# A change to a kernel

A Trainium2 kernel in raw Bass. Each change is traced through the code before it is run; then its result is given, and at the end why.

## The inputs

The reference program's inputs, by name, type and shape:

~~~text
x: float32 [32, 32, 128]
itok_B_0_63: int32 [32]
L0_cond_W: float32 [64, 128, 128]
L0_cond_b: float32 [64, 128]
L0_ffn_router_weight: float32 [8, 128]
L0_ffn_router_bias: float32 [8]
L0_ffn_gate_up_proj: float32 [8, 512, 128]
L0_ffn_gate_up_proj_bias: float32 [8, 512]
L0_ffn_down_proj: float32 [8, 128, 256]
L0_ffn_down_proj_bias: float32 [8, 128]
~~~

## The kernel

This version passes the check below.

~~~python
import concourse.bass as bass
from concourse import mybir
from contextlib import ExitStack
F32 = mybir.dt.float32
F32R = mybir.dt.float32r
BF16 = mybir.dt.bfloat16
I32 = mybir.dt.int32
ALU = mybir.AluOpType
ACT = mybir.ActivationFunctionType
AX_X = mybir.AxisListType.X
P = 128
ALPHA = 1.702
LIMIT = 7.0
TOP_K = 4
WARM_UP = 12
PE_AHEAD = 2
ACT_AHEAD = 1
def adaln_moe_ffn_kernel(
    nc: bass.Bass,
    x_t: bass.AP,
    cat_ids: bass.AP,
    cond_w: bass.AP,
    params: bass.AP,
    gate_up_w: bass.AP,
    down_w: bass.AP,
    out_t: bass.AP,
):
    D, N = x_t.shape
    C = cond_w.shape[0]
    B = cat_ids.shape[1]
    S = N // B
    E = gate_up_w.shape[0]
    I2 = gate_up_w.shape[2]
    KT = I2 // 2 // P
    J = 2 * KT
    HALF = 512
    NH = N // HALF
    BH = HALF // S
    T = N // P
    TH = T // NH
    Q = NH * KT
    QUARTER = HALF // 2
    QUARTERS = N // QUARTER
    BQ = QUARTER // S
    SHARE = [{"sp": 4, "act": 2, "pool": 2}, {"sp": 2, "act": 2, "pool": 4},
             {"sp": 4, "act": 0, "pool": 4}, {"sp": 4, "act": 0, "pool": 4}]
    QUEUES = ("sp", "act", "pool")
    PIECES = [(0, HALF), (HALF, QUARTER), (HALF + QUARTER, QUARTER)]
    GROUPS = 2
    assert D == P and N == NH * HALF and NH == 2 and KT == 2 and E % 2 == 0 and E >= 6 and QUARTERS == len(SHARE)
    def of(e, times, plus=0):
        if isinstance(e, int):
            return times * e + plus
        k, c = e
        return k * (2 * times) + (times * c + plus)
    def after(e, more):
        return e + more if isinstance(e, int) else (e[0], e[1] + more)
    with ExitStack() as ctx:
        def sb(name, shape, dt=F32):
            return ctx.enter_context(nc.sbuf_tensor(name, shape, dt))
        def pb(name, shape):
            return ctx.enter_context(nc.psum_tensor(name, shape, F32))
        def sem(name):
            return ctx.enter_context(nc.semaphore(name))
        y = sb("y", [P, N])
        w_sel = sb("w_sel", [P, B, D])
        cat_bc = sb("cat_bc", [C, B], I32)
        cat_f = sb("cat_f", [C, B])
        onehot = sb("onehot", [C, B])
        prm = sb("prm", [P, params.shape[1]])
        idle = sb("idle", [P, HALF], BF16)
        act_bias = sb("act_bias", [P, E, J])
        bias_now = sb("bias_now", [P, 2, J])
        h = sb("h", [P, N])
        h_hi = sb("h_hi", [P, N], F32R)
        h_lo = sb("h_lo", [P, N], F32R)
        gu_raw = sb("gu_raw", [P, 2, I2])
        gu_hi = [sb(f"gu_hi{i}", [P, I2], F32R) for i in range(2)]
        gu_lo = [sb(f"gu_lo{i}", [P, I2], F32R) for i in range(2)]
        dn = [sb(f"dn{i}", [P, KT * D]) for i in range(2)]
        dn_hi = [sb(f"dn_hi{i}", [P, D], F32R) for i in range(2)]
        dn_lo = [sb(f"dn_lo{i}", [P, D], F32R) for i in range(2)]
        gate = sb("gate", [P, 2, HALF])
        up = sb("up", [P, 2, HALF])
        z = sb("z", [P, 2, Q, HALF])
        z_hi = [sb(f"z_hi{half}", [P, HALF], F32R) for half in range(NH)]
        z_lo = [sb(f"z_lo{half}", [P, HALF], F32R) for half in range(NH)]
        scaled = sb("scaled", [P, NH, HALF])
        lg = sb("lg", [P, NH, TH, E])
        gap = sb("gap", [P, TH, E, E])
        before = sb("before", [P, TH, E, E])
        rank = sb("rank", [P, TH, E])
        top = sb("top", [P, TH])
        shifted = sb("shifted", [P, NH, TH, E])
        minus_one = sb("minus_one", [P, 1])
        table_probe = sb("table_probe", [P, 1])
        silu_s = sb("silu_s", [P, NH, TH, E])
        rest = sb("rest", [P, TH, E])
        inv_rest = sb("inv_rest", [P, TH, E])
        expd = sb("expd", [P, TH, E])
        kept = sb("kept", [P, TH, E])
        denom = sb("denom", [P, TH])
        rdenom = sb("rdenom", [P, TH])
        comb = sb("comb", [P, NH, TH, E])
        comb_t = sb("comb_t", [E, N])
        comb_bc = sb("comb_bc", [P, E, N])
        gate_ps = pb("gate_ps", [P, 2, HALF])
        up_ps = pb("up_ps", [P, 2, HALF])
        down_ps = pb("down_ps", [P, NH, HALF])
        misc_ps = pb("misc_ps", [P, 2, HALF])
        lg_ps = misc_ps[:, 0, 0:TH * E].rearrange("p (t e) -> p t e", e=E)
        cuts = [0]
        for width in (E, E * J, E, E, D, P, E * E, 1):
            cuts.append(cuts[-1] + width)
        router_w, gub, dnb, rb, cond_b, ident, least_gap, row_no = (
            prm[:, a:b] for a, b in zip(cuts, cuts[1:]))
        gub = gub.rearrange("p (e j) -> p e j", j=J)
        cond_b = cond_b[0:C, :]
        least_gap = least_gap.rearrange("p (e j) -> p e j", e=E)
        row_no = row_no[0:C, :]
        x_loaded = [sem(f"x_loaded{i}") for i in range(NH)]
        w_loaded = [sem(f"w_loaded{i}") for i in range(QUARTERS * GROUPS)]
        w_loaded_pool = [sem(f"w_loaded_pool{i}") for i in range(QUARTERS * GROUPS)]
        prm_loaded = sem("prm_loaded")
        cat_loaded = sem("cat_loaded")
        gu_loaded = [sem(f"gu_loaded{i}") for i in range(2)]
        dn_loaded = [sem(f"dn_loaded{i}") for i in range(2)]
        comb_loaded = [[sem(f"comb_loaded{half}_{i}") for i in range(2)] for half in range(NH)]
        out_stored = sem("out_stored")
        idle_ready = sem("idle_ready")
        minus_one_ready = sem("minus_one_ready")
        onehot_ready = sem("onehot_ready")
        biases_ready = sem("biases_ready")
        hps_ready = sem("hps_ready")
        hi_ready = sem("hi_ready")
        lo_ready = sem("lo_ready")
        logits_ready = sem("logits_ready")
        shifted_ready = sem("shifted_ready")
        silu_ready = sem("silu_ready")
        rank_ready = sem("rank_ready")
        comb_ready = sem("comb_ready")
        combt_ready = sem("combt_ready")
        combt_copied = sem("combt_copied")
        bias_placed = sem("bias_placed")
        w_hi_ready = sem("w_hi_ready")
        w_lo_ready = sem("w_lo_ready")
        dn_hi_ready = sem("dn_hi_ready")
        dn_lo_ready = sem("dn_lo_ready")
        z_hi_ready = sem("z_hi_ready")
        z_lo_ready = sem("z_lo_ready")
        gate_ready = sem("gate_ready")
        up_ready = sem("up_ready")
        gate_done = sem("gate_done")
        up_done = sem("up_done")
        up_clamped = sem("up_clamped")
        z_done = sem("z_done")
        down_step = sem("down_step")
        down_read = [sem(f"down_read{half}") for half in range(NH)]
        y_added = sem("y_added")
        pool_added = sem("pool_added")
        dve_step = sem("dve_step")
        block = ctx.enter_context(nc.Block())
        def batches(t, queue, g):
            first = t * BQ + sum(SHARE[t][other] for other in QUEUES[:QUEUES.index(queue)])
            count = SHARE[t][queue] // GROUPS
            return range(first + g * count, first + (g + 1) * count)
        def id_registers(engine, queue):
            return [[engine.alloc_register(f"{queue}_id{t}_{i}") for i in range(SHARE[t][queue])]
                    for t in range(QUARTERS)]
        def load_ids(engine, regs, t, queue):
            first, count = batches(t, queue, 0)[0], SHARE[t][queue]
            for i in range(0, count, 4):
                engine.load(regs[t][i:i + 4], cat_ids[0:1, first + i:first + min(i + 4, count)])
        def gather(engine, regs, t, queue, loaded):
            for g in range(GROUPS):
                for b in batches(t, queue, g):
                    c = engine.snap(regs[t][b - batches(t, queue, 0)[0]], min_val=0, max_val=C - 1)
                    engine.dma_start(w_sel[:, b:b + 1, :],
                                     cond_w[bass.ds(c, 1), :, :].rearrange("c d k -> d c k")
                                     ).then_inc(loaded[t * GROUPS + g], 16)
        def load_down(engine, e, slot):
            engine.dma_start(dn[slot][:, :], down_w[bass.ds(of(e, 1), 1), :, :].rearrange("e p n -> p (e n)")
                             ).then_inc(dn_loaded[slot], 16)
        def add(engine, half, first=0, count=HALF):
            cols = slice(half * HALF + first, half * HALF + first + count)
            return engine.tensor_tensor(y[:, cols], y[:, cols], scaled[:, half, first:first + count], ALU.add)
        def store(engine, piece):
            first, count = PIECES[piece]
            if piece == 0:
                engine.wait_ge(pool_added, 3)
            else:
                engine.wait_ge(y_added, NH * (E - 2) + piece)
            engine.dma_start(out_t[:, first:first + count], y[:, first:first + count]).then_inc(out_stored, 16)
        @block.sync
        def _(sp):
            regs = id_registers(sp, "sp")
            def load_gate_up(e, slot):
                sp.dma_start(gu_raw[:, slot, :],
                             gate_up_w[bass.ds(of(e, 1), 1), :, :].rearrange("e d j -> d (e j)")
                             ).then_inc(gu_loaded[slot], 16)
            def load_comb(e, half):
                sl = slice(half * HALF, (half + 1) * HALF)
                sp.dma_start(comb_bc[:, e, sl], comb_t[e:e + 1, sl].unsqueeze(1).to_broadcast([1, P, HALF])
                             ).then_inc(comb_loaded[half][e % 2], 16)
            sp.dma_start(prm[:, :], params).then_inc(prm_loaded, 16)
            load_ids(sp, regs, 0, "sp")
            load_ids(sp, regs, 1, "sp")
            gather(sp, regs, 0, "sp", w_loaded)
            load_gate_up(0, 0)
            gather(sp, regs, 1, "sp", w_loaded)
            load_ids(sp, regs, 2, "sp")
            load_ids(sp, regs, 3, "sp")
            gather(sp, regs, 2, "sp", w_loaded)
            gather(sp, regs, 3, "sp", w_loaded)
            load_gate_up(1, 1)
            load_down(sp, 0, 0)
            load_down(sp, 1, 1)
            def reload_gate_up(e):
                sp.wait_ge(w_lo_ready, e - 1)
                load_gate_up(e, e % 2)
            reload_gate_up(2)
            reload_gate_up(3)
            for half in range(NH):
                sp.wait_ge(combt_copied, half + 1)
                load_comb(0, half)
                load_comb(1, half)
            reload_gate_up(4)
            for e in range(2, E):
                for half in range(NH):
                    sp.wait_ge(comb_loaded[half][e % 2], 16 * (e // 2))
                    load_comb(e, half)
            for e in range(5, E):
                reload_gate_up(e)
            store(sp, 0)
            store(sp, 2)
            sp.wait_ge(out_stored, 16 * len(PIECES))
        def split_hi(act, e, slot):
            act.wait_ge(gu_loaded[slot], of(e, 8, 16 - 8 * slot))
            nc.scalar.copy(gu_hi[slot][:, :], gu_raw[:, slot, :]).then_inc(w_hi_ready, 1)
            nc.scalar.copy(bias_now[:, slot, :], act_bias[:, bass.ds(of(e, 1), 1), :].rearrange("p e j -> p (e j)")
                           ).then_inc(bias_placed, 1)
        @block.scalar
        def _(act):
            regs = id_registers(act, "act")
            act.dma_start(y[:, 0:HALF], x_t[:, 0:HALF]).then_inc(x_loaded[0], 16)
            load_ids(act, regs, 0, "act")
            gather(act, regs, 0, "act", w_loaded)
            load_ids(act, regs, 1, "act")
            gather(act, regs, 1, "act", w_loaded)
            act.wait_ge(minus_one_ready, 1)
            nc.scalar.activation(table_probe[:, :], minus_one[:, :], ACT.Silu)
            act.dma_start(y[:, HALF:N], x_t[:, HALF:N]).then_inc(x_loaded[1], 16)
            def copy_h(t):
                sl = slice(t * QUARTER, (t + 1) * QUARTER)
                act.wait_ge(hps_ready, t + 1)
                nc.scalar.copy(h_hi[:, sl], down_ps[:, t % 2, 0:QUARTER]).then_inc(hi_ready, 1)
                nc.scalar.copy(h[:, sl], down_ps[:, t % 2, 0:QUARTER]).then_inc(down_read[t % 2], 1)
            def down_upper(e, slot):
                act.wait_ge(dn_loaded[slot], of(e, 8, 16 - 8 * slot))
                nc.scalar.copy(dn_hi[slot][:, :], dn[slot][:, (KT - 1) * D:KT * D]).then_inc(dn_hi_ready, 1)
            def z_upper(e, slot, half):
                q = half * KT + KT - 1
                act.wait_ge(z_done, of(e, Q, q + 1))
                if e != 0:
                    act.wait_ge(down_step, of(e, Q, q + 1 - Q))
                nc.scalar.copy(z_hi[half][:, :], z[:, slot, q, :]).then_inc(z_hi_ready, 1)
            def router_silu(half):
                act.wait_ge(shifted_ready, half + 1)
                nc.scalar.activation(silu_s[:, half], shifted[:, half], ACT.Silu, bias=minus_one[:, 0:1]
                                     ).then_inc(silu_ready, 1)
            def copy_comb(half):
                act.wait_ge(combt_ready, half + 1)
                nc.scalar.copy(comb_t[:, half * HALF:(half + 1) * HALF], misc_ps[0:E, 1 - half, :]
                               ).then_inc(combt_copied, 1)
            def gate_of(e, slot, q):
                if q == 0:
                    act.wait_ge(bias_placed, of(e, 1, 1))
                act.wait_ge(gate_ready, of(e, Q, q + 1))
                if e != 0 or q >= 2:
                    act.wait_ge(z_done, of(e, Q, q - 1))
                nc.scalar.activation(gate[:, q % 2, :], gate_ps[:, q % 2, :], ACT.Silu,
                                     bias=bias_now[:, slot, q % KT:q % KT + 1], scale=ALPHA).then_inc(gate_done, 1)
            def up_of(e, slot, q):
                act.wait_ge(up_ready, of(e, Q, q + 1))
                nc.scalar.activation(up[:, q % 2, :], up_ps[:, q % 2, :], ACT.Identity,
                                     bias=bias_now[:, slot, KT + q % KT:KT + q % KT + 1], scale=1.0 / ALPHA).then_inc(up_done, 1)
            def pair(e, slot, q):
                gate_of(e, slot, q)
                up_of(e, slot, q)
            act.wait_ge(biases_ready, 2)
            split_hi(act, 0, 0)
            copy_h(0)
            copy_h(1)
            pair(0, 0, 0)
            pair(0, 0, 1)
            router_silu(0)
            split_hi(act, 1, 1)
            copy_h(2)
            copy_h(3)
            copy_comb(0)
            pair(0, 0, 2)
            router_silu(1)
            pair(0, 0, 3)
            down_upper(0, 0)
            def pairs(e, slot, qs):
                for q in qs:
                    pair(e, slot, q)
                    if q == 1:
                        split_hi(act, after(e, 1), 1 - slot)
                        z_upper(after(e, -1), 1 - slot, 1)
                    if q == 3:
                        z_upper(e, slot, 0)
                    if q == 0:
                        act.wait_ge(down_step, of(e, Q, -Q))
                        load_down(act, e, slot)
                    if q == 2:
                        down_upper(e, slot)
            copy_comb(1)
            for q in range(ACT_AHEAD):
                pair(1, 1, q)
            with act.Fori(0, E // 2 - 1) as k:
                for slot in (1, 0):
                    e = (k, 2 - slot)
                    pairs(e, slot, range(ACT_AHEAD, Q))
                    pairs(after(e, 1), 1 - slot, range(ACT_AHEAD))
            for q in range(ACT_AHEAD, Q):
                pair(E - 1, 1, q)
            store(act, 1)
        @block.vector
        def _(dve):
            steps = [0]
            def link(ins):
                steps[0] += 1
                ins.then_inc(dve_step, 1)
                dve.wait_ge(dve_step, steps[0])
            def bc(ap):
                return ap.unsqueeze(2).to_broadcast([P, TH, E])
            nc.vector.memset(idle[:, :], 0.0).then_inc(idle_ready, 1)
            nc.vector.memset(minus_one[:, :], -1.0).then_inc(minus_one_ready, 1)
            dve.wait_ge(cat_loaded, 16)
            link(nc.vector.tensor_copy(cat_f[:, :], cat_bc[:, :]))
            dve.wait_ge(prm_loaded, 16)
            nc.vector.tensor_scalar(onehot[:, :], cat_f[:, :], row_no, None, ALU.is_equal).then_inc(onehot_ready, 1)
            nc.vector.tensor_scalar(act_bias[:, :, 0:KT], gub[:, :, 0:KT], ALPHA, None, ALU.mult).then_inc(biases_ready, 1)
            nc.vector.tensor_scalar(act_bias[:, :, KT:J], gub[:, :, KT:J], 1.0, 1.0 / ALPHA, ALU.add, ALU.mult).then_inc(biases_ready, 1)
            def split_lo(e, slot):
                dve.wait_ge(w_hi_ready, of(e, 1, 1))
                nc.vector.tensor_tensor(gu_lo[slot][:, :], gu_raw[:, slot, :], gu_hi[slot][:, :].bitcast(F32),
                                        ALU.subtract).then_inc(w_lo_ready, 1)
            def h_rest(t):
                sl = slice(t * QUARTER, (t + 1) * QUARTER)
                dve.wait_ge(hi_ready, t + 1)
                dve.wait_ge(down_read[t % 2], t // 2 + 1)
                nc.vector.tensor_tensor(h_lo[:, sl], h[:, sl], h_hi[:, sl].bitcast(F32),
                                        ALU.subtract).then_inc(lo_ready, 1)
            def router(half):
                own_lg, s = lg[:, half], shifted[:, half]
                dve.wait_ge(logits_ready, half + 1)
                link(nc.vector.tensor_tensor(own_lg, lg_ps, rb.unsqueeze(1).to_broadcast([P, TH, E]), ALU.add))
                link(nc.vector.tensor_reduce(top[:, :], own_lg, AX_X, ALU.max))
                nc.vector.tensor_tensor(s, own_lg, bc(top[:, :]), ALU.subtract).then_inc(shifted_ready, 1)
                link(nc.vector.tensor_tensor(gap[:, :, :, :], own_lg.unsqueeze(2).to_broadcast([P, TH, E, E]),
                                             own_lg.unsqueeze(3).to_broadcast([P, TH, E, E]), ALU.subtract))
                link(nc.vector.tensor_tensor(before[:, :, :, :], gap[:, :, :, :],
                                             least_gap.unsqueeze(1).to_broadcast([P, TH, E, E]), ALU.is_ge))
                nc.vector.tensor_reduce(rank[:, :, :], before[:, :, :, :], AX_X, ALU.add).then_inc(rank_ready, 1)
                dve.wait_ge(silu_ready, half + 1)
                link(nc.vector.scalar_tensor_tensor(rest[:, :, :], s, -1.0, silu_s[:, half], ALU.add, ALU.subtract))
                link(nc.vector.reciprocal(inv_rest[:, :, :], rest[:, :, :]))
                link(nc.vector.tensor_tensor(expd[:, :, :], silu_s[:, half], inv_rest[:, :, :], ALU.mult))
                dve.wait_ge(rank_ready, half + 1)
                link(nc.vector.scalar_tensor_tensor(kept[:, :, :], rank[:, :, :], float(TOP_K), expd[:, :, :],
                                                    ALU.is_lt, ALU.mult))
                link(nc.vector.tensor_reduce(denom[:, :], kept[:, :, :], AX_X, ALU.add))
                link(nc.vector.reciprocal(rdenom[:, :], denom[:, :]))
                nc.vector.tensor_tensor(comb[:, half], kept[:, :, :], bc(rdenom[:, :]), ALU.mult
                                        ).then_inc(comb_ready, 1)
            def clamp(e, q):
                dve.wait_ge(up_done, of(e, Q, q + 1))
                nc.vector.tensor_scalar(up[:, q % 2, :], up[:, q % 2, :], (1.0 - LIMIT) / ALPHA,
                                        (1.0 + LIMIT) / ALPHA, ALU.max, ALU.min).then_inc(up_clamped, 1)
            def activate(e, slot, q):
                dve.wait_ge(gate_done, of(e, Q, q + 1))
                dve.wait_ge(up_clamped, of(e, Q, q + 1))
                nc.vector.scalar_tensor_tensor(z[:, slot, q, :], gate[:, q % 2, :], SILU_AT_LIMIT,
                                               up[:, q % 2, :], ALU.min, ALU.mult).then_inc(z_done, 1)
            def pair(e, slot, q):
                clamp(e, q)
                activate(e, slot, q)
            def z_lower(e, slot, half):
                dve.wait_ge(z_hi_ready, of(e, NH, half))
                nc.vector.tensor_tensor(z_lo[half][:, :], z[:, slot, half * KT + KT - 1, :],
                                        z_hi[half][:, :].bitcast(F32), ALU.subtract).then_inc(z_lo_ready, 1)
            def weight(e, half, first=0, count=HALF):
                cols = slice(half * HALF + first, half * HALF + first + count)
                return nc.vector.scalar_tensor_tensor(
                    scaled[:, half, first:first + count], down_ps[:, half, first:first + count],
                    dnb[:, bass.ds(of(e, 1), 1)],
                    comb_bc[:, bass.ds(of(e, 1), 1), cols].rearrange("p e n -> p (e n)"),
                    ALU.add, ALU.mult)
            def weight_half(e, slot, half):
                dve.wait_ge(comb_loaded[half][slot], of(e, 8, 16 - 8 * slot))
                dve.wait_ge(down_step, of(e, Q, KT * (half + 1)))
                weight(e, half).then_inc(down_read[half], 1)
            def add_half(e, half):
                dve.wait_ge(down_read[half], of(e, 1, 3))
                add(nc.vector, half).then_inc(y_added, 1)
            split_lo(0, 0)
            h_rest(0)
            h_rest(1)
            pair(0, 0, 0)
            router(0)
            h_rest(2)
            h_rest(3)
            pair(0, 0, 1)
            split_lo(1, 1)
            router(1)
            pair(0, 0, 2)
            pair(0, 0, 3)
            def step(e, slot, last=False):
                before, its_slot = after(e, -1), 1 - slot
                clamp(e, 0)
                activate(e, slot, 0)
                clamp(e, 1)
                if not last:
                    z_lower(before, its_slot, 1)
                activate(e, slot, 1)
                weight_half(before, its_slot, 0)
                clamp(e, 2)
                if not last:
                    add_half(before, 0)
                activate(e, slot, 2)
                clamp(e, 3)
                if not last:
                    z_lower(e, slot, 0)
                weight_half(before, its_slot, 1)
                activate(e, slot, 3)
                if not last:
                    add_half(before, 1)
            with dve.Fori(0, E // 2 - 1) as k:
                step((k, 1), 1)
                step((k, 2), 0)
            step(E - 1, 1, last=True)
            dve.wait_ge(pool_added, 1)
            weight_half(E - 1, 1, 0)
            dve.wait_ge(comb_loaded[1][1], 16 * (E // 2))
            dve.wait_ge(down_step, E * Q)
            dve.wait_ge(pool_added, 2)
            for piece in range(2):
                weight(E - 1, 1, piece * QUARTER, QUARTER).then_inc(down_read[1], 1)
            for piece in range(2):
                dve.wait_ge(down_read[1], E + 2 + piece)
                add(nc.vector, 1, piece * QUARTER, QUARTER).then_inc(y_added, 1)
        @block.gpsimd
        def _(pool):
            regs = id_registers(pool, "pool")
            pool.dma_start(cat_bc[:, :], cat_ids.partition_broadcast(C)).then_inc(cat_loaded, 16)
            for t in range(QUARTERS):
                load_ids(pool, regs, t, "pool")
                gather(pool, regs, t, "pool", w_loaded_pool)
            def down_lower(e, slot):
                pool.wait_ge(dn_hi_ready, of(e, 1, 1))
                nc.gpsimd.tensor_tensor(dn_lo[slot][:, :], dn[slot][:, (KT - 1) * D:KT * D],
                                        dn_hi[slot][:, :].bitcast(F32), ALU.subtract).then_inc(dn_lo_ready, 1)
            def split_lo(e, slot):
                pool.wait_ge(w_hi_ready, of(e, 1, 1))
                nc.gpsimd.tensor_tensor(gu_lo[slot][:, :], gu_raw[:, slot, :], gu_hi[slot][:, :].bitcast(F32),
                                        ALU.subtract).then_inc(w_lo_ready, 1)
            down_lower(0, 0)
            with pool.Fori(0, E // 2 - 1) as k:
                for slot in (1, 0):
                    e = (k, 2 - slot)
                    split_lo(after(e, 1), 1 - slot)
                    down_lower(e, slot)
            pool.wait_ge(y_added, NH * (E - 2))
            for e, half in ((E - 2, 0), (E - 2, 1), (E - 1, 0)):
                pool.wait_ge(down_read[half], e + 3)
                if e == E - 1:
                    pool.wait_ge(pool_added, 2)
                add(nc.gpsimd, half).then_inc(pool_added, 1)
        @block.tensor
        def _(pe):
            def stay_warm(count):
                for _ in range(count):
                    nc.tensor.matmul(misc_ps[:, 1, :], idle[:, 0:P], idle[:, :], start=True, stop=True)
            def condition_bias(t):
                if t >= 2:
                    pe.wait_ge(down_read[t % 2], t // 2)
                hots = onehot[:, t * BQ:(t + 1) * BQ].unsqueeze(2).to_broadcast([C, BQ, S])
                nc.tensor.matmul(down_ps[:, t % 2, 0:QUARTER], cond_b, hots, start=True, stop=False)
                pe.wait_ge(x_loaded[t // 2], 16)
            def condition(t, g):
                pool_count = SHARE[t]["pool"] // GROUPS
                pe.wait_ge(w_loaded[t * GROUPS + g], 16 * (BQ // GROUPS - pool_count))
                pe.wait_ge(w_loaded_pool[t * GROUPS + g], 16 * pool_count)
                for queue in QUEUES:
                    for b in batches(t, queue, g):
                        at = (b - t * BQ) * S
                        last = nc.tensor.matmul(down_ps[:, t % 2, at:at + S], w_sel[:, b, :],
                                                y[:, b * S:(b + 1) * S], start=False, stop=(b == (t + 1) * BQ - 1))
                if g == GROUPS - 1:
                    last.then_inc(hps_ready, 1)
            def logits(t):
                half = t // 2
                if t == 2:
                    pe.wait_ge(shifted_ready, 1)
                pe.wait_ge(down_read[t % 2], half + 1)
                for i in range(QUARTER // P):
                    at = t * QUARTER + i * P
                    last = nc.tensor.matmul(lg_ps[:, (at - half * HALF) // P, :], h[:, at:at + P], router_w,
                                            start=True, stop=True)
                if t % 2 == 1:
                    last.then_inc(logits_ready, 1)
            def transpose_comb(half):
                pe.wait_ge(comb_ready, half + 1)
                for t in range(TH):
                    last = nc.tensor.transpose(misc_ps[0:E, 1 - half, t * P:(t + 1) * P], comb[:, half, t, :], ident)
                last.then_inc(combt_ready, 1)
            def product(ps, slot, tile, first, count, wait_lo=None):
                js = slice(tile * P, (tile + 1) * P)
                ns = slice(first, first + count)
                nc.tensor.matmul(ps, gu_lo[slot][:, js], h_hi[:, ns], start=True, stop=False)
                nc.tensor.matmul(ps, gu_hi[slot][:, js], h_hi[:, ns], start=False, stop=False)
                if wait_lo is not None:
                    pe.wait_ge(lo_ready, wait_lo)
                return nc.tensor.matmul(ps, gu_hi[slot][:, js], h_lo[:, ns], start=False, stop=True)
            def quarter_pair(t, q):
                pe.wait_ge(hi_ready, t + 1)
                cols = slice(t * QUARTER, (t + 1) * QUARTER)
                gate = product(gate_ps[:, q, cols], 0, q, t * QUARTER, QUARTER, t + 1)
                up = product(up_ps[:, q, cols], 0, KT + q, t * QUARTER, QUARTER)
                if t == 1:
                    gate.then_inc(gate_ready, 1)
                    up.then_inc(up_ready, 1)
            def gate_of(e, slot, q, wait_lo=None):
                pe.wait_ge(gate_done, of(e, Q, q - 1))
                product(gate_ps[:, q % 2, :], slot, q % KT, q // KT * HALF, HALF, wait_lo).then_inc(gate_ready, 1)
            def up_of(e, slot, q):
                pe.wait_ge(up_done, of(e, Q, q - 1))
                product(up_ps[:, q % 2, :], slot, KT + q % KT, q // KT * HALF, HALF).then_inc(up_ready, 1)
            def down(e, slot, q, split=True):
                half, tile = q // KT, q % KT
                if tile == 0:
                    pe.wait_ge(down_read[half], of(e, 1, 2))
                ps = down_ps[:, half, :]
                if split and tile == KT - 1:
                    pe.wait_ge(dn_lo_ready, of(e, 1, 1))
                    pe.wait_ge(z_lo_ready, of(e, NH, half))
                    nc.tensor.matmul(ps, dn_lo[slot][:, :], z_hi[half][:, :], start=False, stop=False)
                    nc.tensor.matmul(ps, dn_hi[slot][:, :], z_hi[half][:, :], start=False, stop=False)
                    last = nc.tensor.matmul(ps, dn_hi[slot][:, :], z_lo[half][:, :], start=False, stop=True)
                else:
                    pe.wait_ge(z_done, of(e, Q, q + 1))
                    last = nc.tensor.matmul(ps, dn[slot][:, tile * D:(tile + 1) * D], z[:, slot, q, :],
                                            start=(tile == 0), stop=(tile == KT - 1))
                last.then_inc(down_step, 1)
            def weights_ready(e):
                pe.wait_ge(w_lo_ready, of(e, 1, 1))
            pe.wait_ge(idle_ready, 1)
            stay_warm(WARM_UP)
            pe.wait_ge(prm_loaded, 16)
            pe.wait_ge(onehot_ready, 1)
            condition_bias(0)
            stay_warm(2)
            condition(0, 0)
            stay_warm(3)
            condition(0, 1)
            condition_bias(1)
            stay_warm(3)
            condition(1, 0)
            weights_ready(0)
            quarter_pair(0, 0)
            condition(1, 1)
            quarter_pair(0, 1)
            logits(0)
            quarter_pair(1, 0)
            quarter_pair(1, 1)
            logits(1)
            condition_bias(2)
            condition(2, 0)
            stay_warm(1)
            condition(2, 1)
            condition_bias(3)
            condition(3, 0)
            stay_warm(1)
            condition(3, 1)
            logits(2)
            transpose_comb(0)
            logits(3)
            pe.wait_ge(hi_ready, QUARTERS)
            for q in range(2, Q):
                gate_of(0, 0, q, QUARTERS)
                up_of(0, 0, q)
            def products(e, slot, q, split=True):
                if q == 0:
                    weights_ready(e)
                gate_of(e, slot, q)
                up_of(e, slot, q)
                if q == 0:
                    pe.wait_ge(dn_loaded[1 - slot], of(after(e, -1), 8, 16 - 8 * (1 - slot)))
                down(after(e, -1), 1 - slot, q, split)
            products(1, 1, 0)
            transpose_comb(1)
            products(1, 1, 1, split=False)
            with pe.Fori(0, E // 2 - 1) as k:
                for slot in (1, 0):
                    e = (k, 2 - slot)
                    for q in range(PE_AHEAD, Q):
                        products(e, slot, q)
                    for q in range(PE_AHEAD):
                        products(after(e, 1), 1 - slot, q)
            for q in range(PE_AHEAD, Q):
                products(E - 1, 1, q, split=False)
            pe.wait_ge(dn_loaded[1], 8 * (E - 2) + 16)
            for q in range(Q):
                down(E - 1, 1, q, split=False)
def _silu_at_limit():
    import math
    a = ALPHA * LIMIT
    return a / (1.0 + math.exp(-a))
SILU_AT_LIMIT = _silu_at_limit()
def kernel(x, itok_B_0_63, L0_cond_W, L0_cond_b, L0_ffn_router_weight, L0_ffn_router_bias,
           L0_ffn_gate_up_proj, L0_ffn_gate_up_proj_bias, L0_ffn_down_proj, L0_ffn_down_proj_bias):
    import numpy as np
    import concourse.bacc as bacc
    from concourse import mybir as mb
    from concourse.bass_utils import run_bass_kernel_spmd
    x = np.asarray(x)
    bsz, s, d = x.shape
    n = bsz * s
    gu = np.asarray(L0_ffn_gate_up_proj)
    dnw = np.asarray(L0_ffn_down_proj)
    e, i2, _ = gu.shape
    kt = i2 // 2 // P
    gub = np.asarray(L0_ffn_gate_up_proj_bias).reshape(e, 2 * kt, P).transpose(2, 0, 1).reshape(P, e * 2 * kt)
    cond_b = np.zeros((P, d), np.float32)
    cond_b[:L0_cond_b.shape[0]] = np.asarray(L0_cond_b)
    least_gap = np.where(np.tril(np.ones((e, e), bool), -1), 0.0, np.finfo(np.float32).tiny).astype(np.float32)
    arrays = {
        "x_t": x.reshape(n, d).T,
        "cat_ids": np.asarray(itok_B_0_63).reshape(1, bsz),
        "cond_w": np.asarray(L0_cond_W),
        "params": np.concatenate([
            np.asarray(L0_ffn_router_weight).T, gub, np.asarray(L0_ffn_down_proj_bias).T,
            np.broadcast_to(np.asarray(L0_ffn_router_bias).reshape(1, e), (P, e)), cond_b,
            np.eye(P, dtype=np.float32), np.broadcast_to(least_gap.reshape(1, e * e), (P, e * e)),
            np.arange(P, dtype=np.float32).reshape(P, 1)], axis=1),
        "gate_up_w": gu.transpose(0, 2, 1),
        "down_w": dnw.reshape(e, d, kt, P).transpose(0, 3, 2, 1).reshape(e, P, kt * d),
    }
    arrays = {k: np.ascontiguousarray(v) for k, v in arrays.items()}
    nc = bacc.Bacc("TRN2", target_bir_lowering=False, num_devices=1)
    args = [nc.dram_tensor(k, a.shape, mb.dt.from_np(a.dtype), kind="ExternalInput").ap() for k, a in arrays.items()]
    args.append(nc.dram_tensor("out_t", (d, n), mb.dt.float32, kind="ExternalOutput").ap())
    adaln_moe_ffn_kernel(nc, *args)
    got = run_bass_kernel_spmd(nc, [arrays], core_ids=[0]).results[0]["out_t"]
    return np.ascontiguousarray(np.asarray(got).T).reshape(bsz, s, d)
~~~

## The check

Each version is built for the chip and then run in the instruction-level simulator with its race detector on. The run must end, and the outputs must be finite and agree with the reference within bounds. A version can fail by a data race, a semaphore race, a deadlock, NaN or inf, wrong values, a read of memory that it has not written, or a refusal by the build. The simulator fills memory that was never written with NaN and refuses most reads of bytes that still belong to an earlier tile.

## Change 1, to the kernel above

~~~diff
--- before.py
+++ after.py
@@ -108,6 +108,7 @@
         up_ps = pb("up_ps", [P, 2, HALF])
         down_ps = pb("down_ps", [P, NH, HALF])
         misc_ps = pb("misc_ps", [P, 2, HALF])
+        last_ps = [down_ps[:, NH - 1, 0:QUARTER], misc_ps[:, 0, 0:QUARTER]]
         lg_ps = misc_ps[:, 0, 0:TH * E].rearrange("p (t e) -> p t e", e=E)
         cuts = [0]
         for width in (E, E * J, E, E, D, P, E * E, 1):
@@ -394,7 +395,8 @@
             def weight(e, half, first=0, count=HALF):
                 cols = slice(half * HALF + first, half * HALF + first + count)
                 return nc.vector.scalar_tensor_tensor(
-                    scaled[:, half, first:first + count], down_ps[:, half, first:first + count],
+                    scaled[:, half, first:first + count],
+                    down_ps[:, half, :] if count == HALF else last_ps[first // count],
                     dnb[:, bass.ds(of(e, 1), 1)],
                     comb_bc[:, bass.ds(of(e, 1), 1), cols].rearrange("p e n -> p (e n)"),
                     ALU.add, ALU.mult)
@@ -444,11 +446,10 @@
             dve.wait_ge(pool_added, 1)
             weight_half(E - 1, 1, 0)
             dve.wait_ge(comb_loaded[1][1], 16 * (E // 2))
-            dve.wait_ge(down_step, E * Q)
             dve.wait_ge(pool_added, 2)
             for piece in range(2):
+                dve.wait_ge(down_step, (E - 1) * Q + KT + 1 + piece)
                 weight(E - 1, 1, piece * QUARTER, QUARTER).then_inc(down_read[1], 1)
-            for piece in range(2):
                 dve.wait_ge(down_read[1], E + 2 + piece)
                 add(nc.vector, 1, piece * QUARTER, QUARTER).then_inc(y_added, 1)
         @block.gpsimd
@@ -538,11 +539,11 @@
             def up_of(e, slot, q):
                 pe.wait_ge(up_done, of(e, Q, q - 1))
                 product(up_ps[:, q % 2, :], slot, KT + q % KT, q // KT * HALF, HALF).then_inc(up_ready, 1)
-            def down(e, slot, q, split=True):
+            def down(e, slot, q, split=True, first=0, count=HALF):
                 half, tile = q // KT, q % KT
                 if tile == 0:
                     pe.wait_ge(down_read[half], of(e, 1, 2))
-                ps = down_ps[:, half, :]
+                ps = down_ps[:, half, :] if count == HALF else last_ps[first // count]
                 if split and tile == KT - 1:
                     pe.wait_ge(dn_lo_ready, of(e, 1, 1))
                     pe.wait_ge(z_lo_ready, of(e, NH, half))
@@ -551,9 +552,11 @@
                     last = nc.tensor.matmul(ps, dn_hi[slot][:, :], z_lo[half][:, :], start=False, stop=True)
                 else:
                     pe.wait_ge(z_done, of(e, Q, q + 1))
-                    last = nc.tensor.matmul(ps, dn[slot][:, tile * D:(tile + 1) * D], z[:, slot, q, :],
+                    last = nc.tensor.matmul(ps, dn[slot][:, tile * D:(tile + 1) * D],
+                                            z[:, slot, q, first:first + count],
                                             start=(tile == 0), stop=(tile == KT - 1))
-                last.then_inc(down_step, 1)
+                if count == HALF or tile == KT - 1:
+                    last.then_inc(down_step, 1)
             def weights_ready(e):
                 pe.wait_ge(w_lo_ready, of(e, 1, 1))
             pe.wait_ge(idle_ready, 1)
@@ -574,15 +577,13 @@
             quarter_pair(0, 1)
             logits(0)
             quarter_pair(1, 0)
-            quarter_pair(1, 1)
             logits(1)
             condition_bias(2)
             condition(2, 0)
-            stay_warm(1)
+            quarter_pair(1, 1)
             condition(2, 1)
             condition_bias(3)
             condition(3, 0)
-            stay_warm(1)
             condition(3, 1)
             logits(2)
             transpose_comb(0)
@@ -600,8 +601,10 @@
                     pe.wait_ge(dn_loaded[1 - slot], of(after(e, -1), 8, 16 - 8 * (1 - slot)))
                 down(after(e, -1), 1 - slot, q, split)
             products(1, 1, 0)
+            gate_of(1, 1, 1)
             transpose_comb(1)
-            products(1, 1, 1, split=False)
+            up_of(1, 1, 1)
+            down(0, 0, 1, split=False)
             with pe.Fori(0, E // 2 - 1) as k:
                 for slot in (1, 0):
                     e = (k, 2 - slot)
@@ -612,8 +615,11 @@
             for q in range(PE_AHEAD, Q):
                 products(E - 1, 1, q, split=False)
             pe.wait_ge(dn_loaded[1], 8 * (E - 2) + 16)
-            for q in range(Q):
+            for q in range(KT):
                 down(E - 1, 1, q, split=False)
+            for piece in range(2):
+                for q in range(KT, Q):
+                    down(E - 1, 1, q, False, piece * QUARTER, QUARTER)
 def _silu_at_limit():
     import math
     a = ALPHA * LIMIT
~~~

### Trace

1. The hunks, in the diff's order.
- `last_ps`: two views, `down_ps[:, 1, 0:256]` and `misc_ps[:, 0, 0:256]`.
- `weight`: its PSUM operand is `down_ps[:, half, :]` for a full half, otherwise `last_ps[first // count]`.
- DVE tail: one `down_step >= E*Q` wait becomes one wait per piece, and each add follows its own weight.
- `down`: gains `first` and `count`. The output, the z columns and the `down_step` increment depend on them.
- PE prologue: `quarter_pair(1, 1)` moves behind `condition(2, 0)`, and two `stay_warm(1)` go.
- PE at expert 1: `products(1, 1, 1, split=False)` is written out, with `transpose_comb(1)` between its gate and up products.
- PE tail: the last half is done as two 256-column pieces.

2. Views. `down_ps` and `misc_ps` are each `[P, 2, 512]` fp32, so each index of dim 1 is 2 KiB, one bank. The four PSUM tensors take 2+2+2+2 = 8 banks, and none is added. `last_ps[0]` lies in down bank 1, `last_ps[1]` in misc bank 0. Both have 128 partitions by 256 fp32, starting at a bank start, which is legal for a matmul output. `NH`, `QUARTER` and both tensors are defined above the line. `first // count` gives 0//256 = 0 and 256//256 = 1.

3. `weight` operands. The call has one PSUM tensor input, one SBUF tensor `comb_bc[..., cols]` and a pointer scalar. For piece 1 the columns are 768 to 1024, 256 wide, matching the PSUM view and `scaled[:, 1, 256:512]`. `weight_half` uses count 512 and keeps its old operand. The shapes agree.

4. `down_step` counts. Does the conditional increment still match every waiter? Before the last expert the value is (E-1)*Q. Tail q=0 and q=1 use full width and add 2. Piece 0, q=2 has count 256 and tile 0: no increment. Piece 0, q=3 has tile KT-1: +1, giving (E-1)*Q+3. Piece 1 gives (E-1)*Q+4. DVE waits for `(E - 1) * Q + KT + 1 + piece`, that is +3 and +4. With E=6 these are 23 and 24, the exact totals. `weight_half(E-1, 1, 0)` wants (E-1)*Q+2, met by q=1. The other waiters, `z_upper` and `load_down`, ask for earlier values. PE alone increments, and the Trainium skill's TensorE page says MATMULs complete in program order, so 23 implies that piece 0 has landed.

5. Bank use in the tail. While DVE reads down bank 1 after 23, PE writes piece 1. Is that the same bank? Piece 1 goes to misc bank 0, so no. The Trainium skill's PSUM page makes one bank and quadrant used by two engines at once an error, and a start flag clears bits over the whole bank. Piece 1's start touches only misc bank 0, so piece 0's sums are untouched. PE's writes to down bank 1 begin after `down_read[1] >= of(E-1, 1, 2)` = E+1. The sequence there is 2 from `copy_h`, then one per expert, so E+1 is the read of expert E-2, half 1. The earlier reader has finished.

6. Misc bank 0's earlier users. DVE reads `lg_ps` in `router(1)` before `comb_ready` reaches 2, and `transpose_comb(1)` waits on that. ACT's `copy_comb(1)` then reads `misc_ps[0:E, 0, :]`. Could the tail overwrite that read? `combt_copied >= 2` gates SP's `load_comb(0, 1)`, whose `comb_loaded[1][0]` gates DVE's first `weight_half(..., 1)`, whose `down_read[1]` precedes the E+1 that the tail awaits. A semaphore chain orders it. No loop code touches `misc_ps`, and `stay_warm` uses bank 1 early.

7. First write of misc bank 0 in the tail: piece 1, q=2 has `start=(tile == 0)` true, q=3 has it false with the same 256 columns. Stale transposes are overwritten on all partitions. `z[:, slot, q, first:first + count]` is complete because `z_done` counts whole q tiles, so q=3 waits for E*Q.

8. DVE tail order. `pool_added >= 2` still stands before the first piece, so the pool has finished reading `scaled[:, 1]` and adding to y half 1. Piece 0 raises `down_read[1]` to E+2, DVE waits E+2 and adds; piece 1 raises it to E+3 and waits E+3. Pool waits E+1 on half 1 and E+2 on half 0, both reached. `y_added` goes to NH*(E-2)+1, then +2: ACT stores columns 512..768 on the first and SP columns 768..1024 on the second. The pieces of `scaled` and y are disjoint, so add 0 before weight 1 harms nothing. The removed E*Q wait is replaced by the piece-1 wait, which equals E*Q.

9. Prologue: can moving `quarter_pair(1, 1)` close a cycle? `condition_bias(2)` now precedes it and needs `down_read[0] >= 1`, from ACT's `copy_h(0)`, and `x_loaded[1]`, issued by ACT before its compute. `condition(2, 0)` needs gathers from SP and pool, whose queues reach them without waiting on compute. `logits(1)` needs `copy_h(1)`. None needs `gate_ready` 2. ACT sits in `pair(0, 0, 1)` until then, after both copies. DVE in `router(0)` waits for `silu_ready` 1, which follows `pair(0, 0, 1)`. `copy_h(2)` comes later on ACT and needs `condition(2, 1)`, which is now after `quarter_pair(1, 1)`. There is no cycle.

10. Prologue banks. Between the matmuls of down bank 0's open group, `quarter_pair(1, 1)` writes gate and up bank 1 only, so the open group keeps its bits. ACT's `pair(0, 0, 0)` reads banks 0 of gate and up. `gate_ready` still goes 1, then 2, in the same order. The removed `stay_warm(1)` calls carry no wait or increment; they only wrote misc bank 1.

11. Expert 1: `gate_of(1, 1, 1)` waits `gate_done >= 4`, from ACT's `pair(0, 0, 3)`. ACT needs `z_done >= 2` and `shifted_ready >= 2` there; DVE does `pair(0, 0, 1)` before `router(1)`, and `logits(3)` is already issued. `copy_comb(1)` comes after `pair(0, 0, 3)` on ACT, so ACT does not need `transpose_comb(1)` first. `up_of` waits `up_done >= 4`, the same pair. `down(0, 0, 1, split=False)` equals what `products` called, and its q=0 branches do not apply. The order is live and writes the same values.

12. Weighing. No step leaves a fault. The riskiest new access is piece 1 in misc bank 0, closed against the old reader by the `comb_loaded` to `down_read[1]` chain and against DVE by the separate bank. The arithmetic per output element is unchanged. The forecast is that the version should pass; the remaining doubt is an unseen builder check.

Verdict before the run: it passes the check (chance of passing: 94 in 100).

### Result

The version passed the check.

## Why change 1 passed

A near version failed with a data race:

~~~text
PsumBankConflict: PSUM bank conflict (core 0): DVE READ(down_ps) and the earlier PE WRITE(down_ps) both use PSUM bank 5, partitions 0-31, and nothing orders them: the earlier instruction is PE instruction #334 and engine DVE is only synchronized with PE instructions through #332.
Prior Instruction I-1286 :  PE Matmult wait:S[z_done]>=32 out=[dt.float32@down_ps_set+768:[[1024, 128], [1, 256]]] in=[dt.float32@z_set+3840:[[4096, 128], [1, 256]], dt.float32@dn1_set+128:[[256, 128], [1, 128]]] start_tensor_calc=False stop_tensor_calc=True tile_size=(128, 128) tile_position=(0, 0)  update:S[down_step]++1
[cut]
~~~

From that version to this one:

~~~diff
--- before.py
+++ after.py
@@ -109,4 +109,5 @@
         down_ps = pb("down_ps", [P, NH, HALF])
         misc_ps = pb("misc_ps", [P, 2, HALF])
+        last_ps = [down_ps[:, NH - 1, 0:QUARTER], misc_ps[:, 0, 0:QUARTER]]
         lg_ps = misc_ps[:, 0, 0:TH * E].rearrange("p (t e) -> p t e", e=E)
         cuts = [0]
@@ -395,5 +396,6 @@
                 cols = slice(half * HALF + first, half * HALF + first + count)
                 return nc.vector.scalar_tensor_tensor(
-                    scaled[:, half, first:first + count], down_ps[:, half, first:first + count],
+                    scaled[:, half, first:first + count],
+                    down_ps[:, half, :] if count == HALF else last_ps[first // count],
                     dnb[:, bass.ds(of(e, 1), 1)],
                     comb_bc[:, bass.ds(of(e, 1), 1), cols].rearrange("p e n -> p (e n)"),
@@ -542,5 +544,5 @@
                 if tile == 0:
                     pe.wait_ge(down_read[half], of(e, 1, 2))
-                ps = down_ps[:, half, first:first + count]
+                ps = down_ps[:, half, :] if count == HALF else last_ps[first // count]
                 if split and tile == KT - 1:
                     pe.wait_ge(dn_lo_ready, of(e, 1, 1))
~~~

The easiest place to break is the tail, where DVE reads the first piece's sum while PE is already forming the second. `wait_ge(down_step, (E - 1) * Q + KT + 1 + piece)` releases the first read before the second piece's matmuls are done. `last_ps` makes that safe: piece 0 lies in bank 1 of `down_ps`, piece 1 in bank 0 of `misc_ps`.

The near version kept both pieces in `down_ps[:, half, first:first + count]`. Its message names a PE write at `down_ps_set+768` with 256 columns, `start_tensor_calc=False`, z offset 3840 = 2048 + 1536 + 256: piece 1, q = 3. DVE is synchronized through #332, likely the last matmul of piece 0, so the read is likely piece 0's `weight`. The columns differ but both use PSUM bank 5. The deciding rule, that two engines need order per bank rather than per address, is in the message and the Trainium skill's PSUM page.

The old contents of `misc_ps` bank 0 are finished with: `copy_comb(1)` reaches the tail through `combt_copied`, `comb_loaded[1][0]` and `down_read[1]`.

On a chip. No chip run of this version is shown, and a pass in the simulator leaves that open.

The trace in hindsight. The forecast was right. Step 5 decided it, asking whether piece 1 shares piece 0's bank; step 6 closed the old reader of the borrowed bank.

Step 5's "after 23" carries over step 4's sample E=6. The near message waits for `z_done` 32 = E*Q, so E is 8 and the two waits are 31 and 32; the argument is unchanged.

Step 9's "issued by ACT before its compute" is false: the Silu on `table_probe` precedes that load on ACT. It waits only for `minus_one_ready`, from a DVE memset that waits for nothing, so no cycle follows.

The pass settles step 12's doubt about a builder check, and the orders in steps 9 and 11 as far as the simulator goes.

To carry over. When a consumer on another engine is released piece by piece from a PSUM result, check that the pieces still being written lie in another bank, not merely other columns, and that the borrowed bank's earlier reader is ordered before its first new write.
